# A change to a kernel

A Trainium2 kernel in Tile for eight cores. Each change is traced through the code before it is run; then its result is given, and at the end why.

## The inputs

From the reference program:

~~~python
kernel_name = 'mk_seq_postln_d1_jaxref_r8_c03fac'
~~~

The reference program's inputs, by name, type and shape, before any split over the cores:

~~~text
L0_attn_x: bfloat16 [1, 2048, 128]
L0_attn_Wq: bfloat16 [128, 128]
L0_attn_Wk: bfloat16 [128, 128]
L0_attn_Wv: bfloat16 [128, 256]
L0_attn_Wg: bfloat16 [128, 256]
L0_attn_Wgk1: bfloat16 [128, 16]
L0_attn_Wgk2: bfloat16 [16, 128]
L0_attn_bgk2: bfloat16 [128]
L0_attn_Wo: bfloat16 [256, 128]
L0_attn_g_norm_weight: bfloat16 [64]
L0_ffn_Wr: bfloat16 [128, 8]
L0_ffn_br: bfloat16 [8]
L0_ffn_W1: bfloat16 [8, 128, 512]
L0_ffn_b1: bfloat16 [8, 512]
L0_ffn_W2: bfloat16 [8, 512, 128]
L0_ffn_b2: bfloat16 [8, 128]
~~~

## The kernel

This version passes the check below.

~~~python
import concourse.bass as bass
from concourse import mybir
from concourse.masks import make_identity
ACT = mybir.ActivationFunctionType
OP = mybir.AluOpType
BF = mybir.dt.bfloat16
F32 = mybir.dt.float32
U16 = mybir.dt.uint16
ET = mybir.EngineType
def input_shard_spec():
    return {"L0_attn_x": (None, ("core_a", "core_b", "hbm"), None)}
def kernel(tc, ins, outs):
    nc = tc.nc
    PE, DV, SC, GP, SY = nc.tensor, nc.vector, nc.scalar, nc.gpsimd, nc.sync
    x, out = ins["L0_attn_x"], outs[0]
    def sync_dep(frm, to, why):
        tc.add_manual_dep(frm.ins, to.ins.name, mybir.DependencyInfo(mybir.DependencyClass.Sync, mybir.DependencyReason.DATA), reason=why)
    with tc.sbuf_pool(name="sb", bufs=1) as sb, tc.sbuf_pool(name="wk", bufs=4) as wk, tc.psum_pool(name="psd", bufs=1) as psd, tc.psum_pool(name="ps", bufs=7) as psp:
        def T(shape, dt, name):
            return sb.tile(shape, dt, name=name)
        def PS(shape, dt=F32, name="p"):
            return psp.tile(shape, dt, name=name, tag="ps")
        SC.preload_act_table_set("natural_log_exp_and_others")
        xn = T([128, 2, 128], BF, "xn")
        SY.dma_start(out=xn[:], in_=x[0].rearrange("(p t) d -> p t d", t=2))
        wg1 = T([128, 16], BF, "wg1")
        SC.dma_start(out=wg1[:], in_=ins["L0_attn_Wgk1"][:, :])
        wg2 = T([17, 128], BF, "wg2")
        SY.dma_start(out=wg2[0:16, :], in_=ins["L0_attn_Wgk2"][:, :])
        SC.dma_start(out=wg2[16:17, :], in_=ins["L0_attn_bgk2"][:].unsqueeze(0))
        wkv = T([128, 384], BF, "wkv")
        SY.dma_start(out=wkv[:, 0:128], in_=ins["L0_attn_Wk"][:, :])
        SY.dma_start(out=wkv[:, 128:384], in_=ins["L0_attn_Wv"][:, :])
        wq = T([128, 128], BF, "wq")
        SY.dma_start(out=wq[:], in_=ins["L0_attn_Wq"][:, :])
        wg = T([128, 256], BF, "wg")
        SY.dma_start(out=wg[:], in_=ins["L0_attn_Wg"][:, :])
        wo = T([128, 2, 128], BF, "wo")
        SY.dma_start(out=wo[:], in_=ins["L0_attn_Wo"].rearrange("(j p) d -> p j d", p=128))
        w1 = T([128, 8, 512], BF, "w1")
        w2 = T([128, 8, 4, 128], BF, "w2")
        w1d = ins["L0_ffn_W1"].rearrange("e d h -> d e h")
        w2d = ins["L0_ffn_W2"].rearrange("e (p c) d -> p e c d", c=4)
        SY.dma_start(out=w1[:, 0:4], in_=w1d[:, 0:4])
        gw = T([128, 1], BF, "gw")
        for j in range(2):
            SY.dma_start(out=gw[64 * j:64 * j + 64, :], in_=ins["L0_attn_g_norm_weight"][:].unsqueeze(1))
        wr = T([128, 8], BF, "wr")
        SY.dma_start(out=wr[:], in_=ins["L0_ffn_Wr"][:, :])
        br = T([128, 8], BF, "br")
        SY.dma_start(out=br[:], in_=ins["L0_ffn_br"][:].unsqueeze(0).broadcast_to([128, 8]))
        b1 = T([128, 8, 4], BF, "b1")
        SY.dma_start(out=b1[:], in_=ins["L0_ffn_b1"].rearrange("e (p c) -> p e c", c=4))
        b2 = T([8, 128], BF, "b2")
        SY.dma_start(out=b2[:], in_=ins["L0_ffn_b2"][:, :])
        late = [SY.dma_start(out=w2[:, 0:4], in_=w2d[:, 0:4]),
                SY.dma_start(out=w1[:, 4:8], in_=w1d[:, 4:8]),
                SY.dma_start(out=w2[:, 4:8], in_=w2d[:, 4:8])]
        idb = T([128, 128], BF, "idb")
        U = T([128, 128], BF, "U")
        nlst, lst = T([128, 128], BF, "nlst"), T([128, 128], BF, "lst")
        nones, ones = T([128, 128], BF, "nones"), T([128, 128], BF, "ones")
        r1 = T([17, 256], BF, "r1")
        hm = T([128, 4, 64], BF, "hm")
        cm = T([128, 8, 4, 16], BF, "cm")
        at = [T([128, 8, 4, 16], BF, f"at{t}") for t in range(2)]
        one1 = T([1, 128], F32, "one1")
        big = T([1, 16], F32, "big")
        lt8, st8 = T([8, 8], F32, "lt8"), T([8, 8], F32, "st8")
        eps, f40 = T([128, 1], F32, "eps"), T([128, 1], F32, "f40")
        bo = T([128, 128], BF, "bo")
        io8 = T([128, 8], F32, "io8")
        wos = T([128, 2, 128], BF, "wos")
        MA = T([128, 512], BF, "MA")
        MB = T([128, 4, 128], BF, "MB")
        MAk = MA[:, 0:256].rearrange("p (i j) -> p i j", i=4)
        zd = T([128, 512], BF, "zd")
        pdum = psd.tile([128, 512], F32, name="pdum")
        msgt = T([1, 128], F32, "msgt")
        msg = T([128, 64], BF, "msg")
        evt = T([8, 128], F32, "evt")
        every = T([128, 8, 64], BF, "every")
        def tril(m, op, val, pat, base=0, mul=1):
            GP.memset(m[:], val)
            GP.affine_select(out=m[:], in_=m[:], pattern=pat, compare_op=op, fill=0.0, base=base, channel_multiplier=mul)
        def warm(*ns):
            for n in ns:
                PE.matmul(pdum[:, 0:n], lhsT=zd[:, 0:128], rhs=zd[:, 0:n], start=True, stop=True)
        def exp16(o, i):
            SC.activation(o, i, ACT.Exp, scale=-1.0 / 16)
        def mb_cols(i):
            n = 16 * (i + 5)
            DV.tensor_tensor(MB[:, i, 0:n], U[:, 16 * i + 71:16 * i + 72].broadcast_to([128, n]), U[:, 0:n], OP.subtract)
        with tc.manual_schedule(engines={ET.PE, ET.Activation, ET.DVE, ET.Pool}):
            make_identity(nc, idb[:])
            tril(U, OP.is_ge, 1.0, [[1, 128]], mul=-1)
            GP.memset(r1[:], 1.0)
            tril(nlst, OP.is_gt, -1.0, [[-1, 128]])
            GP.memset(nones[:], -1.0)
            tril(lst, OP.is_gt, 1.0, [[-1, 128]])
            GP.memset(ones[:], 1.0)
            GP.memset(hm[:], 0.0)
            for h in range(4):
                GP.memset(hm[32 * h:32 * h + 32, h, :], 1.0)
            tril(cm, OP.is_ge, 1.0, [[16, 8], [0, 4], [1, 16]], mul=-1)
            GP.memset(one1[:], 1.0)
            GP.memset(big[:, 0:8], 0.0)
            GP.memset(big[:, 8:16], 1.0e6)
            tril(lt8, OP.is_gt, 1.0, [[-1, 8]])
            tril(st8, OP.is_gt, 1.0, [[1, 8]], mul=-1)
            GP.memset(eps[:], 1e-5)
            GP.memset(f40[:], 40.0)
            DV.memset(zd[:], 0.0)
            DV.memset(MA[:, 0:256], 0.0)
            DV.memset(MB[:], 0.0)
            for t in range(2):
                DV.memset(at[t][:], 0.0)
            for i in range(3):
                mb_cols(i)
            warm(512, 512, 512, 256)
            px = [PS([128, 128], BF, name=f"px{t}") for t in range(2)]
            for t in range(2):
                PE.transpose(px[t][:], xn[:, t, :], idb[:])
            warm(128, 128, 128, 64)
            xt = T([128, 128, 2], BF, "xt")
            xtf = xt[:].rearrange("d p t -> d (p t)")
            DV.tensor_copy(xt[:, :, 0], px[0][:])
            SC.copy(xt[:, :, 1], px[1][:])
            pr = [PS([16, 128], name=f"pr{b}") for b in range(2)]
            for b in range(2):
                PE.matmul(pr[b][:], lhsT=wg1[:], rhs=xtf[:, 128 * b:128 * b + 128], start=True, stop=True)
            warm(128, 128, 128, 64)
            mb_cols(3)
            DV.tensor_copy(MA[:, 384:512], U[:])
            DV.tensor_copy(r1[0:16, 0:128], pr[0][:])
            SC.copy(r1[0:16, 128:256], pr[1][:])
            pz = PS([128, 2, 128], name="pz")
            for b in range(2):
                PE.matmul(pz[:, b, :], lhsT=r1[:, 128 * b:128 * b + 128], rhs=wg2[:], start=True, stop=True)
            for i in range(4):
                n = 16 * (i + 1)
                DV.tensor_tensor(MAk[:, i, 0:n], U[:, 16 * i + 7:16 * i + 8].broadcast_to([128, n]), U[:, 0:n], OP.subtract)
            DV.tensor_tensor(MA[:, 256:384].rearrange("p (i j) -> p i j", i=8), U[:].rearrange("p (i j) -> p i j", i=8),
                             U[:, 7::16].unsqueeze(2).broadcast_to([128, 8, 16]), OP.subtract)
            za = T([128, 2, 128], F32, "za")
            zab = T([128, 2, 128], BF, "zab")
            zm = T([128, 2, 128], BF, "zm")
            SC.activation(za[:], pz[:], ACT.Abs)
            SC.activation(za[:], za[:], ACT.Exp, scale=-1.0)
            SC.activation(zab[:], za[:], ACT.Ln, bias=1.0)
            DV.tensor_scalar(zm[:], pz[:], -160.0, 0.0, OP.max, OP.min)
            pkv = [PS([128, 384], name=f"pkv{b}") for b in range(2)]
            kv = T([128, 2, 384], BF, "kv")
            for b in range(2):
                PE.matmul(pkv[b][:], lhsT=xtf[:, 128 * b:128 * b + 128], rhs=wkv[:], start=True, stop=True)
            DV.tensor_copy(kv[:, 0, :], pkv[0][:])
            prv = PS([128, 2, 128], name="prv")
            prv2 = PS([128, 128], name="prv2")
            def sums(src, l, o, last):
                kw = dict(start=False, stop=last, skip_group_check=True)
                PE.matmul(prv[:, 0, :], lhsT=l[:], rhs=src[:, 0, :], **kw)
                PE.matmul(prv[:, 1, :], lhsT=l[:], rhs=src[:, 1, :], **kw)
                PE.matmul(prv[:, 0, :], lhsT=o[:], rhs=src[:, 1, :], **kw)
            PE.matmul(prv[:].rearrange("p a b -> p (a b)"), lhsT=zd[:, 0:128], rhs=zd[:, 0:256], start=True, stop=True)
            pk = PS([128, 256], name="pk")
            PE.matmul(pk[:], lhsT=wkv[:, 0:128], rhs=xtf, start=True, stop=True)
            sums(zm, nlst, nones, False)
            PE.matmul(prv2[:], lhsT=nlst[:], rhs=zm[:, 0, :], start=True, stop=False)
            sums(zab, lst, ones, True)
            PE.matmul(prv2[:], lhsT=lst[:], rhs=zab[:, 0, :], start=False, stop=True)
            sp = T([128, 2, 128], BF, "sp")
            DV.tensor_tensor(sp[:], zab[:], zm[:], OP.subtract)
            SC.copy(kv[:, 1, :], pkv[1][:])
            ptot = PS([1, 128], name="ptot")
            for b in range(2):
                PE.matmul(ptot[:], lhsT=ones[:, 0:1], rhs=sp[:, b, :], start=(b == 0), stop=(b == 1))
            erv = T([128, 3, 128], BF, "erv")
            exp16(erv[:, 0:2, :], prv[:])
            kr = T([128, 3, 128], BF, "kr")
            kt = T([128, 256], BF, "kt")
            qs = T([128, 256], BF, "qs")
            SCL = 32.0 ** -0.5
            DV.tensor_copy(kt[:], pk[:])
            def mm_M(t, part):
                p = PS([128, 512], name=f"pM{t}{part}")
                PE.matmul(p[:], lhsT=sp[:, t, :], rhs=(MB[:].rearrange("p a b -> p (a b)") if part else MA[:]), start=True, stop=True)
                return p
            pq = PS([128, 256], name="pq")
            PE.matmul(pq[:], lhsT=wq[:], rhs=xtf, start=True, stop=True)
            pM00 = mm_M(0, 0)
            DV.tensor_copy(msgt[:], ptot[:])
            DV.tensor_tensor(kr[:, 0:2, :], erv[:, 0:2, :], kv[:, :, 0:128], OP.mult)
            pS = PS([128, 64], name="pS")
            for b in range(2):
                for h in range(4):
                    PE.matmul(pS[32 * h:32 * h + 32, :], lhsT=kr[:, b, 32 * h:32 * h + 32], rhs=kv[:, b, 128 + 64 * h:192 + 64 * h],
                              start=(b == 0), stop=(b == 1), tile_position=(0, 32 * h))
            pM01 = mm_M(0, 1)
            DV.tensor_scalar(qs[:], pq[:], SCL, None, OP.mult)
            DV.tensor_copy(msg[:], pS[:])
            with tc.collective(replica_groups=[list(range(8))], shared_outs=[evt[:], every[:]], sems=2) as cc:
                s0, s1 = cc.sems
                inc0 = cc.remote_dma_broadcast_einops(evt[:], msgt[:], remote_sem=s0, repeat="R p f -> S (R p) f")
                inc1 = cc.remote_dma_broadcast_einops(every[:], msg[:], remote_sem=s1, repeat="R p f -> S p R f")
                cc.wait_inc(s0, inc0, acquire=[evt[:]])
                cc.wait_inc(s1, inc1, acquire=[every[:]])
            GP.memset(bo[:], 0.0)
            GP.memset(bo[0:64, 0:64], 1.0 / 64)
            GP.memset(bo[64:128, 64:128], 1.0 / 64)
            GP.iota(io8[:], pattern=[[1, 8]], base=0, channel_multiplier=0, allow_small_or_imprecise_dtypes=True)
            eA = [T([128, 512], BF, f"eA{t}") for t in range(2)]
            eB = [T([128, 4, 128], BF, f"eB{t}") for t in range(2)]
            qh = [T([128, 8, 16], BF, f"qh{t}") for t in range(2)]
            qbd = [T([128, 8, 4, 16], BF, f"qbd{t}") for t in range(2)]
            khe = [T([128, 4, 64], BF, f"khe{t}") for t in range(2)]
            kho = [T([128, 4, 128], BF, f"kho{t}") for t in range(2)]
            stb = T([128, 4, 64], BF, "stb")
            qi = T([128, 128], BF, "qi")
            qc = T([128, 256], BF, "qc")
            po = [PS([128, 2, 128], name=f"po{t}") for t in range(2)]
            def ex(t, p0, p1):
                exp16(eA[t][:], p0[:])
                exp16(eB[t][:].rearrange("p a b -> p (a b)"), p1[:])
            def qk(t):
                tk = slice(128 * t, 128 * t + 128)
                DV.tensor_tensor(qh[t][:].rearrange("p a b -> p (a b)"), qs[:, tk], eA[t][:, 256:384], OP.mult)
                (DV if t == 0 else GP).tensor_tensor(qbd[t][:], qh[t][:].unsqueeze(2).broadcast_to([128, 8, 4, 16]), hm[:, :, 0:16].unsqueeze(1).broadcast_to([128, 8, 4, 16]), OP.mult)
                DV.tensor_tensor(khe[t][:], eA[t][:, 0:256].rearrange("p (i j) -> p i j", i=4), kt[:, 128 * t:128 * t + 64].unsqueeze(1).broadcast_to([128, 4, 64]), OP.mult)
                DV.tensor_tensor(kho[t][:], eB[t][:], kt[:, tk].unsqueeze(1).broadcast_to([128, 4, 128]), OP.mult)
            def scores(t):
                pe_, po_ = PS([64, 4, 4, 16], name=f"pate{t}"), PS([128, 4, 4, 16], name=f"pato{t}")
                for i in range(4):
                    PE.matmul(pe_[:, i], lhsT=khe[t][:, i, :], rhs=qbd[t][:, i], start=True, stop=True)
                for i in range(4):
                    PE.matmul(po_[:, i], lhsT=kho[t][:, i, :], rhs=qbd[t][:, 4 + i], start=True, stop=True)
                return pe_, po_
            def intra(b):
                for t in range(2):
                    for h in range(4):
                        h0 = 64 * (h % 2)
                        PE.matmul(po[t][h0:h0 + 64, h // 2, 64 * b:64 * b + 64], lhsT=kv[:, b, 128 + 64 * h:192 + 64 * h],
                                  rhs=at[b][:, :, h, t::2], start=False, stop=False, skip_group_check=True)
            ex(0, pM00, pM01)
            exp16(erv[:, 2, :], prv2[:])
            qk(0)
            DV.tensor_tensor(qc[:, 0:128], qs[:, 0:128], eA[0][:, 384:512], OP.mult)
            pM10 = mm_M(1, 0)
            pM11 = mm_M(1, 1)
            ex(1, pM10, pM11)
            DV.tensor_tensor(kr[:, 2, :], erv[:, 2, :], kv[:, 0, 0:128], OP.mult)
            pats0 = scores(0)
            pP = PS([128, 64], name="pP")
            for h in range(4):
                PE.matmul(pP[32 * h:32 * h + 32, :], lhsT=kr[:, 2, 32 * h:32 * h + 32], rhs=kv[:, 0, 128 + 64 * h:192 + 64 * h],
                          start=True, stop=True, tile_position=(0, 32 * h))
            for t in range(2):
                PE.matmul(po[t][:].rearrange("p a b -> p (a b)"), lhsT=zd[:, 0:128], rhs=zd[:, 0:256], start=True, stop=True)
            pg = PS([128, 2, 256], name="pg")
            for j in range(2):
                PE.matmul(pg[:, j, :], lhsT=wg[:, 128 * j:128 * j + 128], rhs=xtf, start=True, stop=True)
            pid = DV.partition_id()
            tri = T([8, 8], F32, "tri")
            bigr = T([1, 8], F32, "bigr")
            DV.tensor_tensor(tri[:], lt8[:], st8[:, bass.ds(pid, 1)].broadcast_to([8, 8]), OP.mult)
            DV.tensor_copy(bigr[:], big[:, bass.ds(8 - pid, 8)])
            DV.copy_predicated(at[0][0:64, 0:4], cm[0:64, 0:4].bitcast(U16), pats0[0][:])
            DV.copy_predicated(at[0][:, 4:8], cm[:, 4:8].bitcast(U16), pats0[1][:])
            pw = PS([128, 8], name="pw")
            PE.matmul(pw[:], lhsT=one1[:], rhs=bigr[:], start=True, stop=False)
            PE.matmul(pw[:], lhsT=evt[:], rhs=tri[:], start=False, stop=True)
            ws = T([128, 8], BF, "ws")
            exp16(ws[:], pw[:])
            dg = T([128, 8, 128], BF, "dg")
            GP.affine_select(out=dg[:], in_=ws[:].unsqueeze(2).broadcast_to([128, 8, 128]), pattern=[[0, 8], [-1, 128]], compare_op=OP.is_equal, fill=0.0, base=0, channel_multiplier=1)
            sg = T([128, 2, 256], F32, "sg")
            sgb = T([128, 2, 256], BF, "sgb")
            gt = T([128, 2, 256], BF, "gt")
            SC.activation(sg[:], pg[:], ACT.Relu, bias=f40[:])
            SC.activation(sg[:], sg[:], ACT.Exp, scale=-1.0, bias=f40[:])
            SC.activation(sg[:], sg[:], ACT.Ln, bias=1.0)
            SC.activation(sgb[:], sg[:], ACT.Exp, scale=-1.0)
            DV.tensor_scalar(wos[:], wo[:], gw[:], None, OP.mult)
            qk(1)
            intra(0)
            pats1 = scores(1)
            DV.tensor_tensor(stb[:], pP[:].unsqueeze(1).broadcast_to([128, 4, 64]), hm[:], OP.mult)
            DV.tensor_tensor(qi[:], qs[:, 128:256], eA[1][:, 384:512], OP.mult)
            DV.tensor_scalar(qc[:, 128:256], qi[:], eA[0][:, 511:512], None, OP.mult)
            DV.copy_predicated(at[1][0:64, 0:4], cm[0:64, 0:4].bitcast(U16), pats1[0][:])
            DV.copy_predicated(at[1][:, 4:8], cm[:, 4:8].bitcast(U16), pats1[1][:])
            intra(1)
            for t in range(2):
                for j in range(2):
                    PE.matmul(po[t][:, j, 64:128], lhsT=stb[:, 2 * j:2 * j + 2, :].rearrange("p a b -> p (a b)"), rhs=qi[:, t::2], start=False, stop=False, skip_group_check=True)
            DV.tensor_tensor(gt[:], sgb[:], pg[:], OP.mult)
            psi = PS([128, 64], name="psi")
            for s in range(8):
                PE.matmul(psi[:], lhsT=dg[:, s, :], rhs=every[:, s, :], start=(s == 0), stop=(s == 7))
            sin = T([128, 4, 64], BF, "sin")
            got = DV.tensor_tensor(sin[:], psi[:].unsqueeze(1).broadcast_to([128, 4, 64]), hm[:], OP.mult)
            for t in range(2):
                for j in range(2):
                    PE.matmul(po[t][:, j, :], lhsT=sin[:, 2 * j:2 * j + 2, :].rearrange("p a b -> p (a b)"), rhs=qc[:, t::2], start=False, stop=True, skip_group_check=True)
            for d in late:
                sync_dep(d, got, "weights behind the state exchange")
            gtt = gt[:].rearrange("p j (n t) -> p t j n", t=2)
            sq = [T([128, 2, 128], BF, f"sq{t}") for t in range(2)]
            og = [T([128, 2, 128], BF, f"og{t}") for t in range(2)]
            of = [T([128, 2, 128], BF, f"of{t}") for t in range(2)]
            rl = [T([128, 256], F32, f"rl{t}") for t in range(2)]
            rs = [T([128, 2, 128], BF, f"rs{t}") for t in range(2)]
            pms = [PS([128, 256], name=f"pms{t}") for t in range(2)]
            pa = [PS([128, 128], name=f"pa{t}") for t in range(2)]
            px1 = [PS([128, 2, 128], BF, name=f"px1{t}") for t in range(2)]
            x1 = T([128, 2, 128], F32, "x1")
            x1n = T([128, 2, 128], BF, "x1n")
            x1l = T([128, 2, 128], BF, "x1l")
            x1b = T([128, 2, 128], BF, "x1b")
            x1lt = T([128, 2, 128], BF, "x1lt")
            st6 = T([128, 2, 6], F32, "st6")
            mv = T([128, 2, 2], F32, "mv")
            rr = T([128, 2], F32, "rr")
            SC.activation(sq[0][:], po[0][:], ACT.Square)
            SC.activation(sq[1][:], po[1][:], ACT.Square)
            DV.tensor_tensor(og[0][:], gtt[:, 0], po[0][:], OP.mult)
            DV.tensor_tensor(og[1][:], gtt[:, 1], po[1][:], OP.mult)
            for t in range(2):
                PE.matmul(pms[t][:], lhsT=bo[:], rhs=sq[t][:].rearrange("p a b -> p (a b)"), start=True, stop=True)
                PE.matmul(pa[t][:], lhsT=idb[:], rhs=xn[:, t, :], start=True, stop=False)
            warm(512, 256)
            for t in range(2):
                SC.activation(rl[t][:], pms[t][:], ACT.Ln, bias=eps[:])
                SC.activation(rs[t][:].rearrange("p a b -> p (a b)"), rl[t][:], ACT.Exp, scale=-0.5)
                DV.tensor_tensor(of[t][:], og[t][:], rs[t][:], OP.mult)
                for j in range(2):
                    PE.matmul(pa[t][:], lhsT=of[t][:, j, :], rhs=wos[:, j, :], start=False, stop=(j == 1))
                warm(512, 256)
            for t in range(2):
                DV.bn_stats(st6[:, t, :], pa[t][:])
                DV.bn_aggr(mv[:, t, :], st6[:, t, :])
                SC.activation(rr[:, t:t + 1], mv[:, t, 1:2], ACT.Ln, bias=eps[:])
                SC.activation(rr[:, t:t + 1], rr[:, t:t + 1], ACT.Exp, scale=-0.5)
            for t in range(2):
                DV.tensor_scalar(x1n[:, t, :], pa[t][:], mv[:, t, 0:1], rr[:, t:t + 1], OP.subtract, OP.mult)
                PE.transpose(px1[t][:, 0, :], x1n[:, t, :], idb[:])
                if t == 0:
                    SC.copy(x1b[:, t, :], px1[t][:, 0, :])
                else:
                    DV.tensor_copy(x1b[:, t, :], px1[t][:, 0, :])
                warm(256, 256)
            for t in range(2):
                DV.tensor_scalar(x1[:, t, :], pa[t][:], mv[:, t, 0:1], rr[:, t:t + 1], OP.subtract, OP.mult)
                GP.tensor_tensor(x1l[:, t, :], x1[:, t, :], x1n[:, t, :], OP.subtract)
            x1bf = x1b[:].rearrange("p a b -> p (a b)")
            scr = T([128, 2, 8], F32, "scr")
            mx = T([128, 2, 8], F32, "mx")
            ix = T([128, 2, 8], mybir.dt.uint32, "ix")
            ixf = T([128, 2, 2], F32, "ixf")
            ww = T([128, 2, 2], F32, "ww")
            ed = T([128, 2], F32, "ed")
            we = T([128, 2, 8], F32, "we")
            wt2 = T([128, 2, 8], F32, "wt2")
            web = T([128, 2, 8], BF, "web")
            wtb = T([8, 2, 128], BF, "wtb")
            acc = T([128, 2, 128], F32, "acc")
            hb = [None] * 8
            py = [None] * 8
            psc = [None]
            def ffn1(e, dve=()):
                hb[e] = wk.tile([128, 4, 256], BF, name="hb")
                for c2 in range(2):
                    ph = PS([128, 2, 256], name="ph")
                    for k2 in range(2):
                        PE.matmul(ph[:, k2, :], lhsT=w1[:, e, 2 * c2 + k2::4], rhs=x1bf, start=True, stop=True)
                    for k2 in range(2):
                        c = 2 * c2 + k2
                        if c2 in dve:
                            DV.tensor_scalar(hb[e][:, c, :], ph[:, k2, :], b1[:, e, c:c + 1], 0.0, OP.add, OP.max)
                        else:
                            SC.activation(hb[e][:, c, :], ph[:, k2, :], ACT.Relu, bias=b1[:, e, c:c + 1])
            def ffn2(e):
                py[e] = PS([128, 2, 128], name="py")
                for t in range(2):
                    for c in range(4):
                        PE.matmul(py[e][:, t, :], lhsT=hb[e][:, c, 128 * t:128 * t + 128], rhs=w2[:, e, c, :], start=(c == 0), stop=(c == 3))
            def comb(e):
                for t in range(2):
                    DV.scalar_tensor_tensor(acc[:, t, :], py[e][:, t, :], we[:, t, e:e + 1], acc[:, t, :], OP.mult, OP.add)
            def router_scores():
                psc[0] = PS([128, 2, 8], name="psc")
                for t in range(2):
                    PE.transpose(px1[t][:, 1, :], x1l[:, t, :], idb[:])
                    DV.tensor_copy(x1lt[:, t, :], px1[t][:, 1, :])
                for t in range(2):
                    PE.matmul(psc[0][:, t, :], lhsT=x1b[:, t, :], rhs=wr[:], start=True, stop=False)
                    PE.matmul(psc[0][:, t, :], lhsT=x1lt[:, t, :], rhs=wr[:], start=False, stop=True)
            def router_pick():
                DV.tensor_tensor(scr[:], psc[0][:], br[:].unsqueeze(1).broadcast_to([128, 2, 8]), OP.add)
                for t in range(2):
                    DV.max(mx[:, t, :], scr[:, t, :])
                    DV.max_index(ix[:, t, :], mx[:, t, :], scr[:, t, :])
                DV.tensor_tensor(ed[:], mx[:, :, 1], mx[:, :, 0], OP.subtract)
                SC.activation(ed[:], ed[:], ACT.Exp)
                DV.tensor_copy(ixf[:], ix[:, :, 0:2])
                DV.tensor_scalar(ww[:, :, 0], ed[:], 1.0, None, OP.add)
                DV.reciprocal(ww[:, :, 0], ww[:, :, 0])
                DV.tensor_tensor(ww[:, :, 1], ed[:], ww[:, :, 0], OP.mult)
                for k, w_ in ((0, we), (1, wt2)):
                    DV.tensor_tensor(w_[:], io8[:].unsqueeze(1).broadcast_to([128, 2, 8]), ixf[:, :, k:k + 1].broadcast_to([128, 2, 8]), OP.is_equal)
                    DV.tensor_tensor(w_[:], w_[:], ww[:, :, k:k + 1].broadcast_to([128, 2, 8]), OP.mult)
                DV.tensor_tensor(we[:], we[:], wt2[:], OP.add)
                DV.tensor_copy(web[:], we[:])
            def bias2():
                pwt = PS([8, 2, 128], BF, name="pwt")
                for t in range(2):
                    PE.transpose(pwt[:, t, :], web[:, t, :], idb[:])
                DV.tensor_copy(wtb[:], pwt[:])
                pb2 = PS([128, 2, 128], name="pb2")
                for t in range(2):
                    PE.matmul(pb2[:, t, :], lhsT=wtb[:, t, :], rhs=b2[:], start=True, stop=True)
                DV.tensor_tensor(acc[:], x1[:], pb2[:], OP.add)
            fin = T([128, 256], BF, "fin")
            st62 = T([128, 2, 6], F32, "st62")
            mv2 = T([128, 2, 2], F32, "mv2")
            rr2 = T([128, 2], F32, "rr2")
            ffn1(0, (1,))
            router_scores()
            ffn1(1)
            router_pick()
            ffn1(2)
            ffn2(0)
            bias2()
            comb(0)
            ffn2(1)
            for e in range(3, 8):
                ffn1(e, (1,) if e % 2 else ())
                ffn2(e - 1)
                comb(e - 2)
            ffn2(7)
            comb(6)
            for t in range(2):
                DV.scalar_tensor_tensor(acc[:, t, :], py[7][:, t, :], we[:, t, 7:8], acc[:, t, :], OP.mult, OP.add)
                DV.bn_stats(st62[:, t, :], acc[:, t, :])
            for t in range(2):
                DV.bn_aggr(mv2[:, t, :], st62[:, t, :])
            SC.activation(rr2[:], mv2[:, :, 1], ACT.Ln, bias=eps[:])
            SC.activation(rr2[:], rr2[:], ACT.Exp, scale=-0.5)
            for t in range(2):
                DV.tensor_scalar(fin[:, 128 * t:128 * t + 128], acc[:, t, :], mv2[:, t, 0:1], rr2[:, t:t + 1], OP.subtract, OP.mult)
        ev = [T([128, 1024], BF, f"ev{i}") for i in range(2)]
        with tc.collective(replica_groups=[list(range(8))], shared_outs=[ev[0][:], ev[1][:]], sems=2) as cc:
            for i in range(2):
                inc = cc.remote_dma_broadcast_einops(ev[i][:], fin[64 * i:64 * i + 64, :], remote_sem=cc.sems[i], repeat="R (a b) f -> S (R a) (b f)", sizes={"b": 4})
                cc.wait_inc(cc.sems[i], inc, acquire=[ev[i][:]])
        od = out[0].rearrange("(r i a b t) d -> i r a (b t d)", r=8, i=2, a=16, b=4)
        for i in range(2):
            SY.dma_start(out=od[i], in_=ev[i][:])
~~~

## The check

Each version is built for the chip and then run in the instruction-level simulator with its race detector on. The run must end, and the outputs must be finite and agree with the reference within bounds. A version can fail by a data race, a semaphore race, a deadlock, NaN or inf, wrong values, a read of memory that it has not written, or a refusal by the build. The simulator fills memory that was never written with NaN and refuses most reads of bytes that still belong to an earlier tile. Tile gives a tile its slot at its first write; tiles of one tag take their slots in the order in which the code first writes them, while other ready work may be reordered; a deadlock over slots is found when the kernel is built.

## Change 1, to the kernel above

~~~diff
--- before.py
+++ after.py
@@ -168,6 +168,9 @@
             PE.matmul(prv2[:], lhsT=nlst[:], rhs=zm[:, 0, :], start=True, stop=False)
             sums(zab, lst, ones, True)
             PE.matmul(prv2[:], lhsT=lst[:], rhs=zab[:, 0, :], start=False, stop=True)
+            pid = DV.partition_id()
+            tri = T([8, 8], F32, "tri")
+            bigr = T([1, 8], F32, "bigr")
             sp = T([128, 2, 128], BF, "sp")
             DV.tensor_tensor(sp[:], zab[:], zm[:], OP.subtract)
             SC.copy(kv[:, 1, :], pkv[1][:])
@@ -181,6 +184,8 @@
             qs = T([128, 256], BF, "qs")
             SCL = 32.0 ** -0.5
             DV.tensor_copy(kt[:], pk[:])
+            DV.tensor_tensor(tri[:], lt8[:], st8[:, bass.ds(pid, 1)].broadcast_to([8, 8]), OP.mult)
+            DV.tensor_copy(bigr[:], big[:, bass.ds(8 - pid, 8)])
             def mm_M(t, part):
                 p = PS([128, 512], name=f"pM{t}{part}")
                 PE.matmul(p[:], lhsT=sp[:, t, :], rhs=(MB[:].rearrange("p a b -> p (a b)") if part else MA[:]), start=True, stop=True)
@@ -221,12 +226,13 @@
             def ex(t, p0, p1):
                 exp16(eA[t][:], p0[:])
                 exp16(eB[t][:].rearrange("p a b -> p (a b)"), p1[:])
-            def qk(t):
-                tk = slice(128 * t, 128 * t + 128)
-                DV.tensor_tensor(qh[t][:].rearrange("p a b -> p (a b)"), qs[:, tk], eA[t][:, 256:384], OP.mult)
-                (DV if t == 0 else GP).tensor_tensor(qbd[t][:], qh[t][:].unsqueeze(2).broadcast_to([128, 8, 4, 16]), hm[:, :, 0:16].unsqueeze(1).broadcast_to([128, 8, 4, 16]), OP.mult)
+            def q_hat(t):
+                DV.tensor_tensor(qh[t][:].rearrange("p a b -> p (a b)"), qs[:, 128 * t:128 * t + 128], eA[t][:, 256:384], OP.mult)
+            def q_bd(t, eng):
+                eng.tensor_tensor(qbd[t][:], qh[t][:].unsqueeze(2).broadcast_to([128, 8, 4, 16]), hm[:, :, 0:16].unsqueeze(1).broadcast_to([128, 8, 4, 16]), OP.mult)
+            def k_hat(t):
                 DV.tensor_tensor(khe[t][:], eA[t][:, 0:256].rearrange("p (i j) -> p i j", i=4), kt[:, 128 * t:128 * t + 64].unsqueeze(1).broadcast_to([128, 4, 64]), OP.mult)
-                DV.tensor_tensor(kho[t][:], eB[t][:], kt[:, tk].unsqueeze(1).broadcast_to([128, 4, 128]), OP.mult)
+                DV.tensor_tensor(kho[t][:], eB[t][:], kt[:, 128 * t:128 * t + 128].unsqueeze(1).broadcast_to([128, 4, 128]), OP.mult)
             def scores(t):
                 pe_, po_ = PS([64, 4, 4, 16], name=f"pate{t}"), PS([128, 4, 4, 16], name=f"pato{t}")
                 for i in range(4):
@@ -240,67 +246,70 @@
                         h0 = 64 * (h % 2)
                         PE.matmul(po[t][h0:h0 + 64, h // 2, 64 * b:64 * b + 64], lhsT=kv[:, b, 128 + 64 * h:192 + 64 * h],
                                   rhs=at[b][:, :, h, t::2], start=False, stop=False, skip_group_check=True)
+            def select(t, pats):
+                DV.copy_predicated(at[t][0:64, 0:4], cm[0:64, 0:4].bitcast(U16), pats[0][:])
+                DV.copy_predicated(at[t][:, 4:8], cm[:, 4:8].bitcast(U16), pats[1][:])
             ex(0, pM00, pM01)
             exp16(erv[:, 2, :], prv2[:])
-            qk(0)
-            DV.tensor_tensor(qc[:, 0:128], qs[:, 0:128], eA[0][:, 384:512], OP.mult)
             pM10 = mm_M(1, 0)
             pM11 = mm_M(1, 1)
             ex(1, pM10, pM11)
+            q_hat(0)
+            DV.tensor_scalar(wos[:], wo[:], gw[:], None, OP.mult)
+            q_bd(0, DV)
+            k_hat(0)
+            q_hat(1)
+            q_bd(1, GP)
             DV.tensor_tensor(kr[:, 2, :], erv[:, 2, :], kv[:, 0, 0:128], OP.mult)
             pats0 = scores(0)
+            k_hat(1)
             pP = PS([128, 64], name="pP")
             for h in range(4):
                 PE.matmul(pP[32 * h:32 * h + 32, :], lhsT=kr[:, 2, 32 * h:32 * h + 32], rhs=kv[:, 0, 128 + 64 * h:192 + 64 * h],
                           start=True, stop=True, tile_position=(0, 32 * h))
-            for t in range(2):
-                PE.matmul(po[t][:].rearrange("p a b -> p (a b)"), lhsT=zd[:, 0:128], rhs=zd[:, 0:256], start=True, stop=True)
             pg = PS([128, 2, 256], name="pg")
             for j in range(2):
                 PE.matmul(pg[:, j, :], lhsT=wg[:, 128 * j:128 * j + 128], rhs=xtf, start=True, stop=True)
-            pid = DV.partition_id()
-            tri = T([8, 8], F32, "tri")
-            bigr = T([1, 8], F32, "bigr")
-            DV.tensor_tensor(tri[:], lt8[:], st8[:, bass.ds(pid, 1)].broadcast_to([8, 8]), OP.mult)
-            DV.tensor_copy(bigr[:], big[:, bass.ds(8 - pid, 8)])
-            DV.copy_predicated(at[0][0:64, 0:4], cm[0:64, 0:4].bitcast(U16), pats0[0][:])
-            DV.copy_predicated(at[0][:, 4:8], cm[:, 4:8].bitcast(U16), pats0[1][:])
             pw = PS([128, 8], name="pw")
             PE.matmul(pw[:], lhsT=one1[:], rhs=bigr[:], start=True, stop=False)
             PE.matmul(pw[:], lhsT=evt[:], rhs=tri[:], start=False, stop=True)
             ws = T([128, 8], BF, "ws")
-            exp16(ws[:], pw[:])
             dg = T([128, 8, 128], BF, "dg")
-            GP.affine_select(out=dg[:], in_=ws[:].unsqueeze(2).broadcast_to([128, 8, 128]), pattern=[[0, 8], [-1, 128]], compare_op=OP.is_equal, fill=0.0, base=0, channel_multiplier=1)
+            for t in range(2):
+                PE.matmul(po[t][:].rearrange("p a b -> p (a b)"), lhsT=zd[:, 0:128], rhs=zd[:, 0:256], start=True, stop=True)
             sg = T([128, 2, 256], F32, "sg")
             sgb = T([128, 2, 256], BF, "sgb")
             gt = T([128, 2, 256], BF, "gt")
             SC.activation(sg[:], pg[:], ACT.Relu, bias=f40[:])
+            exp16(ws[:], pw[:])
+            GP.affine_select(out=dg[:], in_=ws[:].unsqueeze(2).broadcast_to([128, 8, 128]), pattern=[[0, 8], [-1, 128]], compare_op=OP.is_equal, fill=0.0, base=0, channel_multiplier=1)
             SC.activation(sg[:], sg[:], ACT.Exp, scale=-1.0, bias=f40[:])
             SC.activation(sg[:], sg[:], ACT.Ln, bias=1.0)
             SC.activation(sgb[:], sg[:], ACT.Exp, scale=-1.0)
-            DV.tensor_scalar(wos[:], wo[:], gw[:], None, OP.mult)
-            qk(1)
+            select(0, pats0)
+            warm(512)
+            pats1 = scores(1)
             intra(0)
-            pats1 = scores(1)
+            DV.tensor_tensor(qc[:, 0:128], qs[:, 0:128], eA[0][:, 384:512], OP.mult)
+            DV.tensor_tensor(qi[:], qs[:, 128:256], eA[1][:, 384:512], OP.mult)
             DV.tensor_tensor(stb[:], pP[:].unsqueeze(1).broadcast_to([128, 4, 64]), hm[:], OP.mult)
-            DV.tensor_tensor(qi[:], qs[:, 128:256], eA[1][:, 384:512], OP.mult)
-            DV.tensor_scalar(qc[:, 128:256], qi[:], eA[0][:, 511:512], None, OP.mult)
-            DV.copy_predicated(at[1][0:64, 0:4], cm[0:64, 0:4].bitcast(U16), pats1[0][:])
-            DV.copy_predicated(at[1][:, 4:8], cm[:, 4:8].bitcast(U16), pats1[1][:])
-            intra(1)
+            select(1, pats1)
+            warm(512)
             for t in range(2):
                 for j in range(2):
                     PE.matmul(po[t][:, j, 64:128], lhsT=stb[:, 2 * j:2 * j + 2, :].rearrange("p a b -> p (a b)"), rhs=qi[:, t::2], start=False, stop=False, skip_group_check=True)
-            DV.tensor_tensor(gt[:], sgb[:], pg[:], OP.mult)
+            DV.tensor_scalar(qc[:, 128:256], qi[:], eA[0][:, 511:512], None, OP.mult)
             psi = PS([128, 64], name="psi")
             for s in range(8):
-                PE.matmul(psi[:], lhsT=dg[:, s, :], rhs=every[:, s, :], start=(s == 0), stop=(s == 7))
+                got = PE.matmul(psi[:], lhsT=dg[:, s, :], rhs=every[:, s, :], start=(s == 0), stop=(s == 7))
+            intra(1)
             sin = T([128, 4, 64], BF, "sin")
-            got = DV.tensor_tensor(sin[:], psi[:].unsqueeze(1).broadcast_to([128, 4, 64]), hm[:], OP.mult)
+            DV.tensor_tensor(sin[:], psi[:].unsqueeze(1).broadcast_to([128, 4, 64]), hm[:], OP.mult)
+            DV.tensor_tensor(gt[:], sgb[:], pg[:], OP.mult)
             for t in range(2):
                 for j in range(2):
                     PE.matmul(po[t][:, j, :], lhsT=sin[:, 2 * j:2 * j + 2, :].rearrange("p a b -> p (a b)"), rhs=qc[:, t::2], start=False, stop=True, skip_group_check=True)
+            warm(512)
             for d in late:
                 sync_dep(d, got, "weights behind the state exchange")
             gtt = gt[:].rearrange("p j (n t) -> p t j n", t=2)
@@ -326,15 +335,19 @@
             DV.tensor_tensor(og[1][:], gtt[:, 1], po[1][:], OP.mult)
             for t in range(2):
                 PE.matmul(pms[t][:], lhsT=bo[:], rhs=sq[t][:].rearrange("p a b -> p (a b)"), start=True, stop=True)
+            for t in range(2):
                 PE.matmul(pa[t][:], lhsT=idb[:], rhs=xn[:, t, :], start=True, stop=False)
             warm(512, 256)
             for t in range(2):
                 SC.activation(rl[t][:], pms[t][:], ACT.Ln, bias=eps[:])
+            for t in range(2):
                 SC.activation(rs[t][:].rearrange("p a b -> p (a b)"), rl[t][:], ACT.Exp, scale=-0.5)
                 DV.tensor_tensor(of[t][:], og[t][:], rs[t][:], OP.mult)
                 for j in range(2):
                     PE.matmul(pa[t][:], lhsT=of[t][:, j, :], rhs=wos[:, j, :], start=False, stop=(j == 1))
-                warm(512, 256)
+                if t == 0:
+                    warm(256)
+            warm(512, 512)
             for t in range(2):
                 DV.bn_stats(st6[:, t, :], pa[t][:])
                 DV.bn_aggr(mv[:, t, :], st6[:, t, :])
@@ -342,15 +355,15 @@
                 SC.activation(rr[:, t:t + 1], rr[:, t:t + 1], ACT.Exp, scale=-0.5)
             for t in range(2):
                 DV.tensor_scalar(x1n[:, t, :], pa[t][:], mv[:, t, 0:1], rr[:, t:t + 1], OP.subtract, OP.mult)
+                DV.tensor_scalar(x1[:, t, :], pa[t][:], mv[:, t, 0:1], rr[:, t:t + 1], OP.subtract, OP.mult)
+                GP.tensor_tensor(x1l[:, t, :], x1[:, t, :], x1n[:, t, :], OP.subtract)
                 PE.transpose(px1[t][:, 0, :], x1n[:, t, :], idb[:])
                 if t == 0:
                     SC.copy(x1b[:, t, :], px1[t][:, 0, :])
+                    warm(256, 256)
                 else:
                     DV.tensor_copy(x1b[:, t, :], px1[t][:, 0, :])
-                warm(256, 256)
-            for t in range(2):
-                DV.tensor_scalar(x1[:, t, :], pa[t][:], mv[:, t, 0:1], rr[:, t:t + 1], OP.subtract, OP.mult)
-                GP.tensor_tensor(x1l[:, t, :], x1[:, t, :], x1n[:, t, :], OP.subtract)
+            warm(256)
             x1bf = x1b[:].rearrange("p a b -> p (a b)")
             scr = T([128, 2, 8], F32, "scr")
             mx = T([128, 2, 8], F32, "mx")
@@ -383,9 +396,14 @@
                 for t in range(2):
                     for c in range(4):
                         PE.matmul(py[e][:, t, :], lhsT=hb[e][:, c, 128 * t:128 * t + 128], rhs=w2[:, e, c, :], start=(c == 0), stop=(c == 3))
-            def comb(e):
-                for t in range(2):
-                    DV.scalar_tensor_tensor(acc[:, t, :], py[e][:, t, :], we[:, t, e:e + 1], acc[:, t, :], OP.mult, OP.add)
+            ty = [None] * 8
+            pacc = PS([128, 256], name="pacc")
+            paccv = pacc[:].rearrange("p (t d) -> p t d", t=2)
+            def scale(e):
+                ty[e] = wk.tile([128, 2, 128], BF, name="ty")
+                DV.tensor_tensor(ty[e][:], py[e][:], we[:, :, e:e + 1].broadcast_to([128, 2, 128]), OP.mult)
+            def add(e):
+                PE.matmul(pacc[:], lhsT=idb[:], rhs=ty[e][:].rearrange("p t d -> p (t d)"), start=False, stop=True, skip_group_check=True)
             def router_scores():
                 psc[0] = PS([128, 2, 8], name="psc")
                 for t in range(2):
@@ -415,29 +433,39 @@
                 for t in range(2):
                     PE.transpose(pwt[:, t, :], web[:, t, :], idb[:])
                 DV.tensor_copy(wtb[:], pwt[:])
-                pb2 = PS([128, 2, 128], name="pb2")
-                for t in range(2):
-                    PE.matmul(pb2[:, t, :], lhsT=wtb[:, t, :], rhs=b2[:], start=True, stop=True)
-                DV.tensor_tensor(acc[:], x1[:], pb2[:], OP.add)
+                for t in range(2):
+                    PE.matmul(paccv[:, t, :], lhsT=wtb[:, t, :], rhs=b2[:], start=False, stop=True, skip_group_check=True)
+            def resid():
+                PE.matmul(pacc[:], lhsT=idb[:], rhs=x1n[:].rearrange("p t d -> p (t d)"), start=True, stop=True)
+                PE.matmul(pacc[:], lhsT=idb[:], rhs=x1l[:].rearrange("p t d -> p (t d)"), start=False, stop=True, skip_group_check=True)
             fin = T([128, 256], BF, "fin")
             st62 = T([128, 2, 6], F32, "st62")
             mv2 = T([128, 2, 2], F32, "mv2")
             rr2 = T([128, 2], F32, "rr2")
             ffn1(0, (1,))
+            ffn1(1)
             router_scores()
-            ffn1(1)
+            resid()
+            ffn1(2)
             router_pick()
-            ffn1(2)
             ffn2(0)
+            ffn2(1)
+            ffn1(3, (1,))
+            scale(0)
+            scale(1)
             bias2()
-            comb(0)
-            ffn2(1)
-            for e in range(3, 8):
-                ffn1(e, (1,) if e % 2 else ())
-                ffn2(e - 1)
-                comb(e - 2)
+            add(0)
+            add(1)
+            for e in range(4, 8):
+                ffn1(e, (1,))
+                ffn2(e - 2)
+                scale(e - 2)
+                add(e - 2)
+            ffn2(6)
+            scale(6)
             ffn2(7)
-            comb(6)
+            add(6)
+            SC.copy(acc[:], paccv)
             for t in range(2):
                 DV.scalar_tensor_tensor(acc[:, t, :], py[7][:, t, :], we[:, t, 7:8], acc[:, t, :], OP.mult, OP.add)
                 DV.bn_stats(st62[:, t, :], acc[:, t, :])
~~~

### Trace

1. The hunks, in order.
 - `pid`, `tri`, `bigr` and the two DVE ops that fill them move up, before `mm_M`.
 - `qk` splits into `q_hat`, `q_bd` and `k_hat`. `select` wraps the two `copy_predicated` calls.
 - The middle is reordered: `pM10`/`pM11` come earlier, the `po` zeroing comes after `pw`, `scores(1)` precedes `intra(0)`, `psi` precedes `intra(1)`, and `got` becomes the last `psi` matmul.
 - In the norm section, `pa` starts follow both `pms`, both `Ln` precede the `Exp`s, and `x1`/`x1l` move into the transpose loop.
 - In the FFN, `comb` becomes `scale` (tile `ty`, pool `wk`) and `add` (PSUM tile `pacc`, tag "ps"). `bias2` accumulates into `paccv`, `resid` seeds `pacc`, and the expert order changes.

2. `tri` and `bigr`. They read `lt8`, `st8` and `big`, all written by Pool in the opening block. `pid` comes from `DV.partition_id()` a few lines earlier on the same engine. `st8[:, bass.ds(pid, 1)]` covers columns 0 to 7. `big[:, bass.ds(8 - pid, 8)]` starts at 8 for core 0 and at 1 for core 7, so it ends at column 16 at most. The readers, the two `pw` matmuls, are still later.

3. Does every operand of the split `qk` exist before its read? `ex(0)` and `ex(1)` fill `eA` and `eB` for both t before `q_hat(0)`. `qs` and `kt` were written by DVE before the exchange. `q_bd(0, DV)` follows `q_hat(0)`, `q_bd(1, GP)` follows `q_hat(1)`, and `k_hat(1)` precedes `scores(1)`. `scores(0)` needs `khe[0]`, `kho[0]` and `qbd[0]`, all written above it. Pool reads only `qh[1]` and `hm`, both in SBUF. `kr[:, 2, :]` is written before the `pP` matmuls.

4. PSUM slots in the middle: seven under tag "ps", with `pdum` the eighth bank. Is there an eighth live tile anywhere in code order?
 - At `pM10`, the readers of `prv2`, `pM00`, `pM01`, `pq`, `pS`, `ptot` and `pk` already stand above. `ex(1)` then closes `pM10` and `pM11`.
 - Next come `pate0` 1, `pato0` 2, `pP` 3, `pg` 4, `pw` 5, `po0` 6, `po1` 7. That is exactly seven.
 - `exp16(ws[:], pw[:])` drops to 6 and `select(0, pats0)` to 4 (`pP`, `pg`, `po0`, `po1`).
 - `scores(1)` makes 6, `stb` 5, `select(1, pats1)` 3, `psi` 4; `sin` and `gt` leave `po0` and `po1`.
 The peak equals the limit, and every awaited release has its reader earlier in code order than the write that needs it. No slot cycle follows.

5. Cross-engine waits. PE at `pw` waits for `evt` and so for the exchange. The sends need `msgt` and `msg`, which come from `ptot` and `pS`, earlier on PE. On Pool, `q_bd(1, GP)` now precedes the `dg` select. It needs `qh[1]` from DVE, which depends on `pM10`, before `pw`. ACT runs Relu on `pg`, then `ws`. PE needs `dg` only at `psi`, and DVE needs `psi` only at `sin`. Every wait points backwards in code order, except that of the three late loads on `got`.

6. Does the new `po` order keep the sums? The zeroing matmul with `start=True` covers 128 partitions and columns 0 to 255 of its own bank. The Trainium skill (PSUM) says a first matmul clears the bank's bits for the quadrants written, a later one adds where the bit is set, and TensorE matmuls land in program order. After the zeroing come `intra(0)`, the `stb` terms, `intra(1)` and the `sin` terms, all with `start=False`. The `psi` start lies in another bank. Addition order is the only change.

7. `qc` and `qi`. The first half of `qc` is written after `intra(0)` is issued; `qi` follows. The second half reads `qi` and `eA[0][:, 511:512]`. All precede the `sin` matmuls that read `qc`, and `qi` precedes the `stb` matmuls.

8. `got`. The loop leaves the s=7 matmul in `got`, so `sync_dep(d, got, ...)` ties the three late loads to a PE instruction. Could it need those weights? It reads `dg` and `every`. The late slices `w2[:, 0:4]`, `w1[:, 4:8]` and `w2[:, 4:8]` are first read in the FFN, after it. No cycle arises.

9. Norm section. `pms0`, `pms1`, `pa0`, `pa1` are four tiles after the last `po` readers. Two remain after the `Ln`s, and `px1` makes four again. In the transpose loop, `x1n`, `x1` and `x1l` are written in dependency order, with `mv` and `rr` from the loop above. `GP.tensor_tensor(x1l...)` has only SBUF operands. After `x1`, `pa` is dead.

10. FFN PSUM. `px1` stays live (2) until `router_scores`, which adds `psc`; two `ph` fit beside them. After its copies, `psc` remains, and `resid` makes the first write of `pacc`. Through `ffn1(2)` the count is `pacc`, `psc` and at most two `ph`: 4. After `router_pick`: `pacc`, `py0`, `py1`, plus `ph` in `ffn1(3)`: 5. `scale(0)` and `scale(1)` release both `py` before `pwt`. In the loop at e=5: `pacc`, `py3`, `ph`. At the end: `pacc`, `py6` released by `scale(6)`, then `py7`. All are below seven.

11. `wk` slots. `hb0` to `hb3` fill four; `hb4` at e=4 takes the slot of `hb0`, read by `ffn2(0)` above. At e=5, `hb2` has been read by `ffn2(2)`. At e=7, `hb4` has been read at the e=6 trip. `ty0` and `ty1` coexist; later ones are read by `add` at once, and `ty6` by the last `add`. The growth is 4 × 512 B per partition.

12. Does `pacc` hold the right sum? `resid` writes `x1n` over all 256 columns with `start=True`, then adds `x1l`, so `x1` is rebuilt to nearly two bf16 mantissas. `bias2` adds `wtb`ᵀ·`b2` to each half (K=8, 128 columns). `add` multiplies by the identity. Experts covered: 0, 1, then e−2 = 2 to 5, then 6; expert 7 goes through `scalar_tensor_tensor`. Each appears once. No other start touches that bank, since a PSUM tile is padded to a bank.

13. `scale` legality: `py[e]` is its one PSUM input, and `we[:, :, e:e + 1]` broadcasts to [128, 2, 128] in SBUF, written by `router_pick` earlier on DVE. The output is bf16 in SBUF. One bf16 rounding of the weighted expert output is added, with two experts nonzero per token, ahead of a layer norm whose result is itself bf16. That is of the size of the rounding already in `hb`.

14. Is `acc` written before its read? The old write in `bias2` is gone. `SC.copy(acc[:], paccv)` now writes it after `add(6)`, and the `py[7]` step reads it afterwards. `paccv` is fp32, [128, 2, 128], a shape ACT may read.

15. Weighing. The riskiest new access is the `po1` zeroing at exactly seven live tiles; `exp16(ws[:], pw[:])` and `select(0, pats0)` release slots before the next write needs one. The next risk is `pacc` held open across the FFN, closed by the single `start=True` in `resid` and its private bank. What remains is the small bf16 loss in `ty`. The forecast is a pass.

Verdict before the run: it passes the check (chance of passing: 88 in 100).

### Result

The version passed the check.

## Why change 1 passed

A near version read memory that it had not written, or went out of bounds:

~~~text
concourse.bass_interp.WorkerFailure: Worker process crashed during simulation: 1 (exit code 1), 2 (exit code 1), 3 (exit code 1), 5 (exit code 1), 6 (exit code 1), 7 (exit code 1), 8 (exit code 1)
Worker 1 raised RuntimeError: Attempt to read data for sbuf tensor ws_373 (id: 74) accessed memory that's uninitialized
(The other workers' errors are in this exception's `raised`, and on stderr.)
~~~

From that version to this one:

~~~diff
--- before.py
+++ after.py
@@ -276,5 +276,4 @@
             ws = T([128, 8], BF, "ws")
             dg = T([128, 8, 128], BF, "dg")
-            GP.affine_select(out=dg[:], in_=ws[:].unsqueeze(2).broadcast_to([128, 8, 128]), pattern=[[0, 8], [-1, 128]], compare_op=OP.is_equal, fill=0.0, base=0, channel_multiplier=1)
             for t in range(2):
                 PE.matmul(po[t][:].rearrange("p a b -> p (a b)"), lhsT=zd[:, 0:128], rhs=zd[:, 0:256], start=True, stop=True)
@@ -284,4 +283,5 @@
             SC.activation(sg[:], pg[:], ACT.Relu, bias=f40[:])
             exp16(ws[:], pw[:])
+            GP.affine_select(out=dg[:], in_=ws[:].unsqueeze(2).broadcast_to([128, 8, 128]), pattern=[[0, 8], [-1, 128]], compare_op=OP.is_equal, fill=0.0, base=0, channel_multiplier=1)
             SC.activation(sg[:], sg[:], ACT.Exp, scale=-1.0, bias=f40[:])
             SC.activation(sg[:], sg[:], ACT.Ln, bias=1.0)
~~~

The easiest place to break was the chain `pw` → `ws` → `dg` → `psi`, which the change pulls apart and re-lays around the gate work. `exp16(ws[:], pw[:])` is the only writer of `ws`, and it now stands after `SC.activation(sg[:], pg[:], ACT.Relu, bias=f40[:])`. The line that keeps it right is the `GP.affine_select(out=dg[:], ...)` directly below it. Written there, the Pool read follows the ACT write in code order, so Tile records a read-after-write dependency and makes Pool wait.

The near version has the same `exp16` but leaves the `affine_select` above it, just after `dg = T(...)`. At that point `ws` has no writer, so the read has no write to wait for. The message names exactly that buffer: "sbuf tensor ws_373 ... accessed memory that's uninitialized". Moving that one line is the whole difference between the two versions. The rule, from the printed code and the message, is that Tile by itself orders a read only after writes already traced.

The PSUM side holds as well: seven "ps" tiles are live at the `po` zeroing, and `exp16(ws[:], pw[:])` and `select(0, pats0)` free three before `scores(1)` needs two.

On a chip. No chip run of this version is shown, and a pass in the simulator leaves that open.

The trace in hindsight. The forecast was right, but the deciding pair got only half a line. Step 5 says "ACT runs Relu on `pg`, then `ws`" and "Every wait points backwards in code order"; it never states that `affine_select` follows `exp16`, and step 15 ranks the `po1` zeroing as riskiest instead.

Step 9 is false in "`px1` makes four again". All three readers of `pa[0]` now precede the first transpose, so by code order `pa1` and `px1` 0 are live: two, and two again on the second trip.

Step 10's "5" holds only if both `ph` of `ffn1(3)` are counted; by code order each `ph` is read before the next is written, so `pacc`, `py0`, `py1` and one `ph` make four.

Step 11 tests the wrong tiles at e=5 and e=7, though its sentences are true: `hb5` takes the slot of `hb1`, read by `ffn2(1)`, and `hb7` that of `hb3`, read at e=5.

The build settles that no deadlock over slots arises; the pass settles the `pacc` sum and the bf16 loss in `ty`, for the simulator only.

To carry over. When a change moves the only write of a tile past other work, check that every reader of that tile, on every engine, still stands after the write in code order, since Tile by itself makes a read wait only for a write it has already traced.
